# A change to a kernel

A Trainium2 kernel in raw Bass. Each change is traced through the code before it is run; then its result is given, and at the end why.

## The inputs

The reference program's inputs, by name, type and shape:

~~~text
x: float32 [6250, 160]
src: int32 [206250]
dst: int32 [206250]
edge_attr_16: float32 [206250, 16]
edge_attr_4: float32 [206250, 4]
edge_attr_64: float32 [206250, 64]
L0_gnn_gamma_s: float32 [64]
L0_gnn_beta_s: float32 [64]
L0_gnn_gamma_v: float32 [32]
L0_gnn_Ws_src: float32 [64, 64]
L0_gnn_Wv_src: float32 [32, 32]
L0_gnn_Ws_dst: float32 [64, 64]
L0_gnn_Wv_dst: float32 [32, 32]
L0_gnn_W_rbf: float32 [16, 224]
L0_gnn_W_alpha: float32 [96, 64]
L0_gnn_alpha_dot: float32 [1, 4, 16]
L0_gnn_Ws_val: float32 [96, 64]
L0_gnn_Wv_val: float32 [128, 32]
L0_gnn_Wg: float32 [64, 32]
L0_gnn_w2_ss: float32 [64]
L0_gnn_w2_sv: float32 [64]
L0_gnn_w2_vs: float32 [32]
L0_gnn_w2_vv0: float32 [32]
L0_gnn_w2_vv1: float32 [32]
L0_gnn_Ws_vlin: float32 [96, 64]
L0_gnn_Wv_vlin: float32 [128, 32]
L0_gnn_Wps: float32 [64, 64]
L0_gnn_Wpv: float32 [32, 32]
L1_gnn_si_w0: float32 [64, 64]
L1_gnn_si_w1: float32 [32, 32]
L1_gnn_lin1_w0: float32 [64, 64]
L1_gnn_lin1_w1: float32 [32, 32]
L1_gnn_tp_weight: float32 [64, 224]
L1_gnn_lin2_w0: float32 [96, 64]
L1_gnn_lin2_w1: float32 [96, 32]
~~~

## The kernel

This version passes the check below. Parts that the changes do not touch are left out, as marked.

~~~python
from contextlib import ExitStack
import concourse.bass as bass
from concourse import mybir
import numpy as np
ALU = mybir.AluOpType
ACT = mybir.ActivationFunctionType
AX = mybir.AxisListType.X
F32 = mybir.dt.float32
I32 = mybir.dt.int32
P = 128
NODES = 6250
EDGES = 206250
CS, CV, H, AS, AV, NB = 64, 32, 4, 16, 8, 16
V3 = 3 * CV
C = CS + V3
BLOCKS = -(-NODES // P)
SUPER = -(-EDGES // 512) + (-(-EDGES // 512)) % 2
STEPS = SUPER + BLOCKS - 1
SCANG = -(-SUPER * 4 // P)
SCANT = SCANG * P
WY = 224
BIG = 1.5e38
FAR = 1 << 20
EPS = 1e-5
STEPS += STEPS % 2
# ... lines 26 to 33 stand in the diff
    ("l2s", 96, 64), ("l2v", 96, 32),
]
PLACE, PACKW = {}, 0
for _name, _rows, _cols in PACK:
# ... lines 38 to 62 stand in the diff
def gnn(nc, io):
    tab_src = nc.dram_tensor("tab_src", [BLOCKS * P, C], F32).ap()
# ... lines 65 to 67 left out
    with ExitStack() as top:
        pack = top.enter_context(nc.sbuf_tensor("pack_sb", [P, PACKW], F32))
# ... lines 70 to 73 left out
        yy = top.enter_context(nc.sbuf_tensor("yy", [P, 4 * SUPER], F32))
        psum = top.enter_context(nc.psum_tensor("psum", [P, 8, 512], F32))
        banks = [psum[:, i, :] for i in range(8)]
        g = dict(psum=psum, pack=pack, nodes=nodes, block128=block128, step_s=step_s, step_b=step_b, banks=banks, yy=yy,
                 tab_src=tab_src, tab_dst=tab_dst, tab_conv=tab_conv, h_dram=h_dram, io=io)
        def w(name):
            rows, at, cols = PLACE[name]
            return pack[0:rows, at:at + cols]
# ... lines 82 to 85 left out
            g["alpha"] = mid.enter_context(nc.sbuf_tensor("alpha", [P, SCANT, H], F32))
# ... lines 87 to 95 left out
def constants(nc, g):
    w, io, pack = g["w"], g["io"], g["pack"]
    scaled = [("m1_0", "k1_0", None), ("m1_1", "k1_1", None), ("m2_0", "k2_0", "r2_0"), ("m2_1", "k2_1", "r2_1"),
              ("m2_2", "k2_2", "r2_2")]
    plain = [("ts1", CS ** -0.5), ("tv1", CV ** -0.5),
             ("l2s", (CS + CV) ** -0.5 / 10.0), ("l2v", (CS + CV) ** -0.5 / 10.0)]
    with ExitStack() as ctx:
        sdst = ctx.enter_context(nc.sbuf_tensor("sdst", [P, 4], I32))
# ... lines 104 to 109 left out
        dotw = ctx.enter_context(nc.sbuf_tensor("dotw", [P, CS], F32))
        dots = ctx.enter_context(nc.sbuf_tensor("dots", [P, H], F32))
# ... lines 112 to 115 left out
        summed = ctx.enter_context(nc.semaphore("const_summed"))
        with nc.Block() as block:
# ... lines 118 to 124 left out
            def _(dve):
                links = [0]
                def link(ins):
                    links[0] += 1
                    ins.then_inc(chain, 1)
                    dve.wait_ge(chain, links[0])
# ... lines 131 to 135 left out
                    ins = dve.tensor_scalar(begun[:, c, :], w("count"), start2[:, c:c + 1], None, ALU.is_ge)
                link(ins)
                for name, const, factor in scaled:
                    if factor:
                        ins = dve.tensor_scalar(w(name), w(name), w(const), w(factor), ALU.mult, ALU.mult)
                    else:
# ... lines 142 to 157 stand in the diff
                link(dve.tensor_copy(s_f[:, :], g["banks"][0][:, 0:STEPS]))
                link(dve.tensor_tensor(b_f[:, :], w("count"), s_f[:, :], ALU.subtract))
# ... lines 160 to 169 left out
def node_tables(nc, g, tag, values, ts, tv, scales, outputs, base):
    w, banks = g["w"], g["banks"]
    with ExitStack() as ctx:
        def sb(name, shape):
            return ctx.enter_context(nc.sbuf_tensor(f"{tag}_{name}", shape, F32))
        def sem(name):
            return ctx.enter_context(nc.semaphore(f"{tag}_{name}"))
        width = outputs[0].shape[1]
        turn = width - CS
# ... lines 179 to 181 left out
        picked, turned, kept, mapped, summed, added = (sem(x) for x in ("picked", "turned", "kept", "mapped", "summed", "added"))
# ... lines 183 to 242 left out
                def body(t):
                    sp.wait_ge(summed, t.n + 1)
                    for o, table in enumerate(outputs):
                        sp.dma_start(table.rearrange("(b p) c -> b p c", p=P)[bass.ds(t.n, 1), :, :].rearrange("a p c -> (a p) c"),
                                     out[t.slot][:, o, :]).then_inc(stored[t.slot], 16)
# ... lines 248 to 266 left out
                def link(ins):
                    links[0] += 1
                    ins.then_inc(chain, 1)
                    dve.wait_ge(chain, links[0])
# ... lines 271 to 298 left out
def attention_edges(nc, g):
    w, psum, banks, io = g["w"], g["psum"], g["banks"], g["io"]
    with ExitStack() as ctx:
        def sb(name, shape, dt=F32):
# ... lines 303 to 342 stand in the diff
        minus = banks[7][:, 0:384].rearrange("p (k x c) -> p k x c", k=4, x=3)
# ... lines 344 to 350 stand in the diff
            return min(x, count * SUPER) if isinstance(x, int) else x
        with nc.Block() as block:
            @block.sync
            def _(sp):
                def body(m):
                    t = m + 4
                    if t.inside(SUPER):
# ... lines 358 to 395 stand in the diff
                dve.memset(g["alpha"][:, 4 * SUPER:SCANT, :], 0.0).then_inc(filled, 1)
                dve.wait_ge(filled, 1)
# ... lines 398 to 400 left out
                def body(m):
                    t = m
                    if t.inside(SUPER):
                        v = comps(msg[:, :, CS:C])
                        dve.wait_ge(summed, t.n + 1)
                        dve.wait_ge(ya_done, t.n + 1)
                        wait(dve, cross_done, t.n)
                        wait(dve, dot_done, t.n)
                        wait(dve, rest_done, t.n - 2)
                        for d, out in enumerate((diag[:, :, 0:3, :], plus[:, :, :, :], minus)):
                            ins = dve.tensor_tensor(out, v, cyclic(ya, d), ALU.mult)
                        ins.then_inc(outer_done, 1)
                    t = m + -2
                    if t.inside(SUPER):
# ... lines 415 to 421 stand in the diff
                    if t.inside(SUPER):
                        dve.wait_ge(outer_done, t.n + 1)
                        wait(dve, first_done, t.n)
                        dve.tensor_tensor(cross[:, :, 2::-2, :], plus[:, :, 0:2, :], minus[:, :, 1:3, :], ALU.subtract)
# ... lines 426 to 434 stand in the diff
                            .then_inc(spread, 1)
# ... lines 436 to 441 stand in the diff
                        wait(dve, pe_turned, 3 * t.n - 3)
                        dve.tensor_tensor(out[:, :, 0:384 - P].rearrange("p k (a c) -> p k a c", c=CS)[:, :, 0:4:3, :],
                                          b_w[:, :, 0:P].rearrange("p k (a c) -> p k a c", a=2),
# ... lines 445 to 453 left out
                    if t.inside(SUPER):
                        here = gated[t.slot4]
                        dve.wait_ge(gate_done, t.n + 1)
                        dve.wait_ge(yb_done, t.n + 1)
                        wait(dve, rest_done, t.n)
                        dve.wait_ge(cross_done, last(t.n + 3, 1))
# ... lines 460 to 477 stand in the diff
                        wait(dve, first_done, t.n)
                        wait(dve, outer_done, t.n)
                        dve.tensor_tensor(msg[:, :, :], gsrc[t.slot4][:, :, :], gdst[t.slot4][:, :, :], ALU.add).then_inc(summed, 1)
                    t = m + -2
                    if t.inside(SUPER):
# ... lines 483 to 493 stand in the diff
                        dve.wait_ge(yc_done, t.n + 1)
                        wait(dve, values_done, t.n)
                        dve.tensor_tensor(comps(path2[:, :, :]),
                                          values[t.slot][:, :, V3:P].unsqueeze(2).to_broadcast(three),
                                          yc.unsqueeze(3).to_broadcast(three), ALU.mult).then_inc(path2_done, 1)
# ... lines 499 to 506 stand in the diff
                        dve.tensor_tensor(hout[t.slot4][:, :, CS:C], path2[:, :, :], values[t.slot][:, :, 0:V3], ALU.add)\
                            .then_inc(values_done, 1)
# ... lines 509 to 521 stand in the diff
                    lo, rows = P * b, V3 if b == 2 else P
                    for k in range(4):
                        ins = pe.transpose(b_t[b % 2][0:rows, P * k:P * k + P], first[t.slot][:, k, lo:lo + rows], w("ident"))
                    ins.then_inc(pe_turned, 1)
                def turn2(t, b):
                    for k in range(4):
                        if b < 2:
                            what = second[t.slot][:, k, P * b:P * b + P]
                        else:
                            what = gated[t.slot4][:, k, 8:12, :].rearrange("p b c -> p (b c)")
                        ins = pe.transpose(b_t[(b + 1) % 2][:, P * k:P * k + P], what, w("ident"))
                    ins.then_inc(pe_turned2, 1)
                def maps(t, half):
# ... lines 535 to 543 stand in the diff
                    for i in range(2):
                        e = slice(P * (2 * half + i), P * (2 * half + i) + P)
# ... lines 546 to 549 left out
                def body(m):
# ... lines 551 to 565 stand in the diff
                    if t.inside(SUPER):
                        values_of(t, 1)
                    t = m + -1
                    if t.inside(SUPER):
                        pe.wait_ge(kept, 3 * t.n + 3)
# ... lines 571 to 577 stand in the diff
                    t = m + 1
                    if t.inside(SUPER):
# ... lines 580 to 606 stand in the diff
                    act.activation(first_t[b][0:rows, :], b_t[b % 2][0:rows, :], ACT.Copy).then_inc(kept, 1)
                def keep2(t, b):
                    act.wait_ge(pe_turned2, 3 * t.n + b + 1)
                    act.activation(second_t[b][:, :], b_t[(b + 1) % 2][:, :], ACT.Copy).then_inc(kept2, 1)
                def keep_values(t, half):
                    ks = slice(2 * half, 2 * half + 2)
                    act.wait_ge(pe_values, 2 * t.n + half + 1)
                    act.activation(values[t.slot][:, ks, :], b_h[:, :, 0:P], ACT.Copy)
                    act.activation(hout[t.slot4][:, ks, 0:CS], b_h[:, :, P:192], ACT.Copy).then_inc(values_kept, 1)
                def body(m):
# ... lines 617 to 624 stand in the diff
                        wait(act, stored[t.slot4], 16 * t.quarter)
# ... lines 626 to 631 stand in the diff
                        keep_values(t, 1)
# ... lines 633 to 665 stand in the diff
        def sb(name, shape, dt=F32):
            return ctx.enter_context(nc.sbuf_tensor(f"sm_{name}", shape, dt))
        def sem(name):
            return ctx.enter_context(nc.semaphore(f"sm_{name}"))
        logit = sb("logit", [P, H, SCANT])
# ... lines 671 to 678 left out
        first = sb("first", [P, 2, H])
        loaded, turned, kept, chain, ended, swapped, carried, returned, shifted, exped, back, back_kept = (
            sem(x) for x in ("loaded", "turned", "kept", "chain", "ended", "swapped", "carried", "returned",
                             "shifted", "exped", "back", "back_kept"))
# ... lines 683 to 724 left out
                def link(ins):
                    links[0] += 1
                    ins.then_inc(chain, 1)
                    dve.wait_ge(chain, links[0])
# ... lines 729 to 757 left out
    for sem, value in free:
        wait(sp, sem, value)
    for out, src, sem in loads:
        sp.dma_start(out, src[bass.ds(s, 1)].rearrange("a p c -> (a p) c")).then_inc(sem, 16)
def attention_aggregate(nc, g):
    w, banks, io, agg = g["w"], g["banks"], g["io"], g["agg"]
    W = C + H
    with ExitStack() as ctx:
        def sb(name, shape, dt=F32):
            return ctx.enter_context(nc.sbuf_tensor(f"ag_{name}", shape, dt))
        def sem(name):
            return ctx.enter_context(nc.semaphore(f"ag_{name}"))
        idx = [sb(f"idx{u}", [P, 8], I32) for u in range(8)]
        val = [sb(f"val{u}", [P, 4, C]) for u in range(8)]
# ... lines 772 to 775 left out
        nodes_in, zeroed, hot_done, weighted, ex_done, summed, added = (sem(x) for x in (
            "nodes_in", "zeroed", "hot_done", "weighted", "ex_done", "summed", "added"))
# ... lines 778 to 782 left out
                def body(t):
                    step_loads(sp, t, g["step_s"], ((weighted, t.n - 7), (hot_done, t.n - 7)),
                               ((idx[t.slot8][:, :], io["eidx"], loaded[t.slot8]),
                                (val[t.slot8][:, :, :].rearrange("p k c -> p (k c)"), g["h_dram"], loaded[t.slot8])))
# ... lines 787 to 806 left out
                def body(t):
                    s = act.value_load(g["step_s"][0:1, bass.ds(t.n, 1)], min_val=0, max_val=SUPER - 1)
                    ex = g["alpha"][:, bass.ds(4 * s, 4), :]
                    wait(act, weighted, t.n - 3)
                    wait(act, summed, t.n - 3)
                    act.activation(wide[t.slot4][:, :, :].rearrange("p k (x h) -> p k x h", h=H),
                                   ex.unsqueeze(2).to_broadcast([P, 4, 3, H]), ACT.Copy)
                    act.activation(exval[t.slot4][:, :, C:W], ex, ACT.Copy).then_inc(ex_done, 1)
# ... lines 815 to 839 left out
                def body(t):
                    pe.wait_ge(hot_done, t.n + 1)
                    pe.wait_ge(weighted, t.n + 1)
                    pe.wait_ge(ex_done, t.n + 1)
                    wait(pe, added, t.n - 3)
                    for k in range(4):
                        ins = pe.matmul(banks[t.slot4][:, 0:W], hot[t.slot4][:, k, :], exval[t.slot4][:, k, :],
                                        start=(k == 0), stop=(k == 3))
                    ins.then_inc(summed, 1)
                loop(pe, body, 0, STEPS, STEPS)
def node_update(nc, g, tag, columns, pick, chunks, base, factor):
    w, banks = g["w"], g["banks"]
# ... lines 852 to 854 left out
        picked, turned, kept, mapped, added = (ctx.enter_context(nc.semaphore(f"{tag}_{x}")) for x in (
            "picked", "turned", "kept", "mapped", "added"))
# ... lines 857 to 861 left out
                def body(m):
                    t = m + 1
                    if t.inside(BLOCKS):
                        wait(dve, turned, t.n - 1)
                        pick(dve, row[t.slot], t.n).then_inc(picked, 1)
                    t = m
                    if t.inside(BLOCKS):
                        there = base[:, bass.ds(t.n, 1), :].rearrange("p a c -> p (a c)")
                        dve.wait_ge(mapped, t.n + 1)
                        dve.scalar_tensor_tensor(there, there, factor, b_o[t.slot][:, 0:C], ALU.mult, ALU.add).then_inc(added, 1)
# ... lines 872 to 893 left out
                def body(t):
                    act.wait_ge(turned, t.n + 1)
                    wait(act, mapped, t.n - 1)
                    act.activation(feat[t.slot][0:tall, :, :].rearrange("p i q -> p (i q)"), b_t[t.slot][0:tall, 0:P * len(chunks)],
                                   ACT.Copy).then_inc(kept, 1)
# ... lines 899 to 925 left out
    w, psum, banks, io, agg = g["w"], g["psum"], g["banks"], g["io"], g["agg"]
    WW = 224
    with ExitStack() as ctx:
        def sb(name, shape, dt=F32):
            return ctx.enter_context(nc.sbuf_tensor(f"ce_{name}", shape, dt))
        def sem(name):
            return ctx.enter_context(nc.semaphore(f"ce_{name}"))
        idx_ring = sb("idx", [P, 8, 8], I32)
        idx = [idx_ring[:, u] for u in range(8)]
# ... lines 935 to 943 left out
        diag, plus = sb("diag", [P, 4, 3, CV]), sb("plus", [P, 4, 3, CV])
        cross, dot = sb("cross", [P, 4, 3, CV]), sb("dot", [P, 4, CV])
        loaded, gathered = ([sem(f"{x}{u}") for u in range(8)] for x in ("loaded", "gathered"))
        may_gather, zeroed, raw_done, outer_done, cross_done, plain_done, turned_y, dot_done, prod_done = (sem(x) for x in (
            "may_gather", "zeroed", "raw_done", "outer_done", "cross_done", "plain_done", "turned_y", "dot_done", "prod_done"))
        scaled, weights, summed, added = (sem(x) for x in ("scaled", "weights", "summed", "added"))
        b_w = [psum[:, 2 * u:2 * u + 2, :].rearrange("p b (k c) -> p (b k) c", k=2)[:, :, 0:WW] for u in range(2)]
        b_a = [banks[4 + u][:, 0:384] for u in range(2)]
        minus = banks[6][:, 0:384].rearrange("p (k x c) -> p k x c", k=4, x=3)
        yp = [banks[6][:, 384 + 24 * u:408 + 24 * u].rearrange("p (k j) -> p k j", k=4) for u in range(2)]
        iota = banks[7][:, 0:P]
        def comps(x):
            return x.rearrange("p k (x c) -> p k x c", c=CV)
# ... lines 957 to 959 left out
                def body(t):
                    step_loads(sp, t, g["step_s"], ((scaled, t.n - 7), (weights, t.n - 7), (plain_done, t.n - 7)),
                               ((idx[t.slot8][:, :], io["eidx"], loaded[t.slot8]),
                                (y[t.slot8][:, :, :].rearrange("p k j -> p (k j)"), io["ey6"], loaded[t.slot8]),
                                (query[t.slot8][:, :], io["query"], loaded[t.slot8])))
# ... lines 965 to 967 left out
                def body(t):
                    pool.wait_ge(loaded[t.slot8], 48 * (t.eighth + 1))
                    wait(pool, outer_done, t.n - 7)
                    pool.sem_inc(may_gather, 1)
                    for k in range(4):
                        pool.indirect_dma_start(node[t.slot8][:, k, :], None, g["tab_conv"],
                                                bass.IndirectOffsetOnAxis(ap=idx[t.slot8][:, k:k + 1], axis=0))\
                            .then_inc(gathered[t.slot8], 16)
# ... lines 976 to 1074 left out
def conv_output(nc, g):
# ... lines 1076 to 1081 left out
    with nc.semaphore("out_stored") as stored:
# ... lines 1083 to 1089 left out
def lay_pack(i):
    W = {name: np.zeros((rows, cols), np.float32) for name, rows, cols in PACK}
    L0 = {k[7:]: np.asarray(v) for k, v in i.items() if k.startswith("L0_gnn_")}
# ... lines 1093 to 1097 left out
    W["sidx"][:] = np.arange(4 * P).reshape(4, P).T
    W["ts0"][:, :CS], W["ts0"][:, CS:] = L0["Ws_src"], L0["Ws_dst"]
# ... lines 1100 to 1116 stand in the diff
    W["m2_2"][0:32, 64:96], W["m2_2"][64:96, 64:96] = Wvv[0:32], Wvv[32:64]
    W["m2_2"][32:64, 0:32], W["m2_2"][96:128, 32:64] = Wvv[96:128], Wvv[96:128]
# ... lines 1119 to 1125 left out
    for x in range(3):
        r, place = slice(CV * x, CV * x + CV), CV * ((x + 2) % 3)
# ... lines 1128 to 1138 left out
    for name, (rows, at, cols) in PLACE.items():
        out[0:rows, at:at + cols] = W[name].reshape(rows, cols)
    return out
def lay_inputs(i):
# ... lines 1143 to 1149 left out
    eidx = both.transpose(0, 3, 1, 2).reshape(SUPER, P, 8)
    far = np.array([FAR], dst.dtype)
    sdst = np.concatenate([far, dst[512::512], np.repeat(far, 512 - SUPER)]).reshape(4, P).T
    no = np.array([-1], dst.dtype)
# ... lines 1154 to 1161 stand in the diff
    right = np.concatenate([y0, np.ones_like(rbf)], 2).reshape(SUPER, 64, 256)
# ... lines 1163 to 1169 stand in the diff
    import numpy as _np
# ... lines 1171 to 1174 left out
    arrays, io = {}, {}
    for name, a in lay_inputs(inputs).items():
        a = _np.ascontiguousarray(a)
        arrays[f"in_{name}"] = a
        io[name] = nc.dram_tensor(f"in_{name}", a.shape, _mybir.dt.from_np(a.dtype), kind="ExternalInput").ap()
    io["out"] = nc.dram_tensor("out_nodes", (P, BLOCKS, C), F32, kind="ExternalOutput").ap()
# ... lines 1181 to 1185 left out
~~~

## The check

Each version is built for the chip and then run in the instruction-level simulator with its race detector on. The run must end, and the outputs must be finite and agree with the reference within bounds. A version can fail by a data race, a semaphore race, a deadlock, NaN or inf, wrong values, a read of memory that it has not written, or a refusal by the build. The simulator fills memory that was never written with NaN and refuses most reads of bytes that still belong to an earlier tile. The race detector takes semaphore waits and drains, with what follows from them, as order. Queue order serves between TensorE's matmuls and transposes, except in the row-tile case below; on another engine it does not order a compute instruction's write after an earlier compute instruction's read, whatever the distance. It also counts as data races, when nothing orders them, two engines on one PSUM bank and 32-partition quadrant, reads included; two matmuls from different row tiles of one tiling mode into one bank and quadrant; and two Pool instructions in which different Q7 cores both read or both write the same 16 partitions, the cores being counted from each operand's start partition. A wait on an engine's compute instruction covers its earlier compute instructions. Most reads of SBUF or PSUM bytes last written under another tensor's name are refused, padding included.

## Change 1, to the kernel above

~~~diff
--- before.py
+++ after.py
@@ -26,8 +26,8 @@
 PACK = [
     ("ident", 128, 128), ("ones", 128, 128), ("iota", 128, 128), ("count", 128, STEPS), ("sidx", 128, 4),
     ("ts0", 64, 128), ("tv0", 96, 192), ("gamma_s", 64, 1), ("beta_s", 64, 1), ("gamma_v", 96, 1),
-    ("wy", 128, WY), ("m1_0", 128, 196), ("m1_1", 128, 96), ("m1_2", 96, 96), ("val_t", 64, 128),
-    ("wg", 64, 32), ("adot", 128, 64), ("m2_0", 128, 96), ("m2_1", 128, 96), ("m2_2", 128, 96),
+    ("wy", 64, WY), ("m1_0", 128, 200), ("m1_1", 128, 96), ("m1_2", 96, 96), ("val_t", 64, 128),
+    ("wg", 64, 32), ("adot", 128, 72), ("m2_0", 128, 96), ("m2_1", 128, 96), ("m2_2", 128, 96),
     ("r2_0", 128, 1), ("r2_1", 128, 1), ("r2_2", 128, 1), ("k1_0", 128, 1), ("k1_1", 128, 1),
     ("k2_0", 128, 1), ("k2_1", 128, 1), ("k2_2", 128, 1), ("wps", 64, 64), ("wpv", 96, 96),
     ("ts1", 64, 128), ("tv1", 96, 192), ("tp", 128, 224),
@@ -38,25 +38,25 @@
     PLACE[_name] = (_rows, PACKW, _cols)
     PACKW += _cols
 class At:
-    def __init__(self, n, eighth, slot8):
-        self.n, self.eighth, self.slot8 = n, eighth, slot8
-        self.quarter, self.slot4 = 2 * eighth + slot8 // 4, slot8 % 4
-        self.half, self.slot = 4 * eighth + slot8 // 2, slot8 % 2
-        self.pair, self.odd = slot8 // 2, slot8 % 2
+    def __init__(self, n, turn, place, size):
+        self.n, self.turn, self.place, self.size = n, turn, place, size
+        self.quarter, self.slot4 = turn * (size // 4) + place // 4, place % 4
+        self.half, self.slot = turn * (size // 2) + place // 2, place % 2
+        self.eighth, self.slot8 = turn, place
     def __add__(self, d):
-        return At(self.n + d, self.eighth + (self.slot8 + d) // 8, (self.slot8 + d) % 8)
+        return At(self.n + d, self.turn + (self.place + d) // self.size, (self.place + d) % self.size, self.size)
     def inside(self, count):
         return not isinstance(self.n, int) or 0 <= self.n < count
-def loop(eng, body, first, last, count):
+def loop(eng, body, first, last, count, size=8):
     lo = 8
-    hi = (count - 8) // 8 * 8
+    hi = (count - 8) // size * size
     for m in range(first, lo):
-        body(At(m, m // 8, m % 8))
-    with eng.Fori(lo // 8, hi // 8) as i:
-        for u in range(8):
-            body(At(8 * i + u, i, u))
+        body(At(m, m // size, m % size, size))
+    with eng.Fori(lo // size, hi // size) as i:
+        for u in range(size):
+            body(At(size * i + u, i, u, size))
     for m in range(hi, last):
-        body(At(m, m // 8, m % 8))
+        body(At(m, m // size, m % size, size))
 def wait(eng, sem, value):
     if not isinstance(value, int) or value > 0:
         eng.wait_ge(sem, value)
@@ -142,16 +142,20 @@
                         ins = dve.tensor_scalar(w(name), w(name), w(const), None, ALU.mult)
                 for name, const in plain:
                     ins = dve.tensor_scalar(w(name), w(name), const, None, ALU.mult)
-                link(dve.tensor_scalar(w("adot"), w("adot"), 0.8, None, ALU.mult))
+                dots_of = w("adot").rearrange("p (h a) -> p h a", a=18)[:, :, 0:AS]
+                link(dve.tensor_scalar(dots_of, dots_of, 0.8, None, ALU.mult))
                 at = PLACE["tp"][1]
                 for a, b, const in ((128, 160, 2 ** -0.5), (160, 192, 0.5), (192, 224, 3 ** -0.5)):
                     ins = dve.tensor_scalar(pack[:, at + a:at + b], pack[:, at + a:at + b], const, None, ALU.mult)
                 link(ins)
                 dve.wait_ge(summed, 1)
-                dve.tensor_scalar(w("m1_0")[:, 128:160], g["banks"][1][:, 0:32], w("k1_0"), None, ALU.mult)
-                link(dve.tensor_tensor(dotw[:, :], w("m1_0")[:, 0:CS], w("adot"), ALU.mult))
+                dve.tensor_scalar(w("m1_0")[:, 136:168], g["banks"][1][:, 0:32], w("k1_0"), None, ALU.mult)
+                heads = w("m1_0")[:, 0:72].rearrange("p (h a) -> p h a", a=18)
+                link(dve.tensor_tensor(dotw[:, :].rearrange("p (h a) -> p h a", a=AS), heads[:, :, 0:AS], dots_of, ALU.mult))
                 link(dve.tensor_reduce(dots[:, :], dotw[:, :].rearrange("p (h a) -> p h a", a=AS), AX, ALU.add))
-                link(dve.tensor_scalar(w("m1_0")[:, 160:164], dots[:, :], 0.25, None, ALU.mult))
+                for at, const in ((AS, 0.25), (AS + 1, -0.25)):
+                    ins = dve.tensor_scalar(heads[:, :, at], dots[:, :], const, None, ALU.mult)
+                link(ins)
                 yy4 = yraw[:, :, :]
                 link(dve.tensor_tensor(ysq[:, :, :], yy4[:, :, 1:4], yy4[:, :, 1:4], ALU.mult))
                 link(dve.tensor_reduce(g["yy"][:, :], ysq[:, :, :], AX, ALU.add))
@@ -303,40 +307,41 @@
             return ctx.enter_context(nc.sbuf_tensor(f"ae_{name}", shape, dt))
         def sem(name):
             return ctx.enter_context(nc.semaphore(f"ae_{name}"))
-        idx = [sb(f"idx{u}", [P, 2, 8], I32) for u in range(4)]
-        y_pair = [sb(f"y{u}", [P, 2, 4, 6]) for u in range(4)]
-        y = [y_pair[u // 2][:, u % 2, :, :] for u in range(8)]
+        idx = [sb(f"idx{u}", [P, 8], I32) for u in range(4)]
+        y_early = [sb(f"y_early{u}", [P, 4, 6]) for u in range(4)]
+        y_late = [sb(f"y_late{u}", [P, 4, 6]) for u in range(4)]
+        yy = [sb(f"yy{u}", [P, 4]) for u in range(2)]
         gsrc = [sb(f"gsrc{u}", [P, 4, C]) for u in range(4)]
         gdst = [sb(f"gdst{u}", [P, 4, C]) for u in range(4)]
-        rin_both = [sb(f"rin{u}", [P, 512]) for u in range(2)]
-        rin = [rin_both[u // 2][64 * (u % 2):64 * (u % 2) + 64, :] for u in range(4)]
-        rbfy_both = sb("rbfy", [P, 256])
-        rbfy = [rbfy_both[64 * u:64 * u + 64, :] for u in range(2)]
+        rin = [sb(f"rin{u}", [64, 512]) for u in range(4)]
+        rbfy = [sb(f"rbfy{u}", [64, 256]) for u in range(2)]
         msg = sb("msg", [P, 4, C])
         diag, plus = sb("diag", [P, 4, 4, CV]), sb("plus", [P, 4, 3, CV])
         cross, dot = sb("cross", [P, 4, 3, CV]), sb("dot", [P, 4, CV])
         first = [sb(f"first{u}", [P, 4, 352]) for u in range(2)]
-        mapped = [sb(f"mapped{u}", [P, 4, 196]) for u in range(2)]
+        mapped = [sb(f"mapped{u}", [P, 4, 200]) for u in range(2)]
         spare = g["nodes"][:, :, :].rearrange("p b c -> p (b c)")
         gated = [spare[:, 1664 * u:1664 * u + 1664].rearrange("p (k b c) -> p k b c", k=4, c=CV) for u in range(4)]
         second = [sb(f"second{u}", [P, 4, 256]) for u in range(2)]
-        scored, logit = sb("scored", [P, 4, CS]), sb("logit", [P, 16])
+        scored, bent = sb("scored", [P, 4, 72]), sb("bent", [P, 4, CV])
+        logit = [sb(f"logit{u}", [P, 16]) for u in range(2)]
         path2 = sb("path2", [P, 4, V3])
         values = [sb(f"values{u}", [P, 4, P]) for u in range(2)]
         hout = [sb(f"hout{u}", [P, 4, C]) for u in range(4)]
         first_t = [sb(f"first_t{b}", [P, 512]) for b in range(3)]
         second_t = [sb(f"second_t{b}", [P, 512]) for b in range(3)]
-        idx_in, y_in, rin_in, gathered = ([sem(f"{x}{u}") for u in range(4)] for x in ("idx_in", "y_in", "rin_in", "gathered"))
+        idx_in, early_in, late_in, rin_in, gathered = ([sem(f"{x}{u}") for u in range(4)] for x in (
+            "idx_in", "early_in", "late_in", "rin_in", "gathered"))
         stored = [sem(f"stored{u}") for u in range(4)]
         filled, may_gather = sem("filled"), sem("may_gather")
         ya_done, yb_done, yc_done, summed, spread, outer_done, cross_done, dot_done, first_done = (sem(x) for x in (
             "ya_done", "yb_done", "yc_done", "summed", "spread", "outer_done", "cross_done", "dot_done", "first_done"))
-        gate_done, outer2_done, rest_done, scored_done, logit_done, alpha_done, path2_done, values_done = (sem(x) for x in (
-            "gate_done", "outer2_done", "rest_done", "scored_done", "logit_done", "alpha_done", "path2_done", "values_done"))
+        gate_done, outer2_done, bent_done, rest_done, scored_done, logit_done, path2_done, values_done = (sem(x) for x in (
+            "gate_done", "outer2_done", "bent_done", "rest_done", "scored_done", "logit_done", "path2_done", "values_done"))
         pe_weights, pe_turned, pe_mapped, pe_turned2, pe_values = (sem(x) for x in (
             "pe_weights", "pe_turned", "pe_mapped", "pe_turned2", "pe_values"))
-        kept, mapped_kept, scaled, kept2, values_kept = (sem(x) for x in (
-            "kept", "mapped_kept", "scaled", "kept2", "values_kept"))
+        kept, mapped_kept, scaled, kept2, values_kept, yy_kept, logit_kept = (sem(x) for x in (
+            "kept", "mapped_kept", "scaled", "kept2", "values_kept", "yy_kept", "logit_kept"))
         b_w = psum[:, 0:2, :].rearrange("p b (k c) -> p (b k) c", c=256)[:, :, 0:WY]
         b_t, b_m = banks[2:4], psum[:, 4:6, :]
         b_h = banks[6].rearrange("p (k c) -> p k c", c=256)
@@ -344,7 +349,7 @@
         ya = banks[7][:, 384:404].rearrange("p (k j) -> p k j", k=4)
         yb = banks[7][:, 404:424].rearrange("p (k j) -> p k j", k=4)
         yc = banks[7][:, 424:436].rearrange("p (k j) -> p k j", k=4)
-        adot = banks[7][:, 436:436 + CS]
+        adot = banks[7][:, 436:508]
         def comps(x):
             return x.rearrange("p k (x c) -> p k x c", c=CV)
         def last(x, count):
@@ -358,38 +363,42 @@
                         wait(sp, spread, t.n - 3)
                         sp.dma_start(rin[t.slot4][:, :], io["rin"][t.n]).then_inc(rin_in[t.slot4], 16)
                     t = m + 6
-                    if t.inside(SUPER) and t.odd == 0:
-                        wait(sp, summed, t.n - 6)
-                        sp.dma_start(idx[t.pair][:, :, :], io["eidx2"][t.half].rearrange("p (a c) -> p a c", a=2))\
-                            .then_inc(idx_in[t.pair], 16)
+                    if t.inside(SUPER):
+                        wait(sp, gathered[t.slot4], 128 * t.quarter)
+                        sp.dma_start(idx[t.slot4][:, :], io["eidx"][t.n]).then_inc(idx_in[t.slot4], 16)
                     t = m + 2
-                    if t.inside(SUPER) and t.odd == 0:
-                        wait(sp, yc_done, t.n - 6)
-                        wait(sp, scaled, t.n - 6)
-                        sp.dma_start(y_pair[t.pair][:, :, :, :].rearrange("p a k j -> p (a k j)"), io["ey2"][t.half])\
-                            .then_inc(y_in[t.pair], 16)
+                    if t.inside(SUPER):
+                        wait(sp, yb_done, t.n - 3)
+                        sp.dma_start(y_early[t.slot4][:, :, :].rearrange("p k j -> p (k j)"), io["ey6"][t.n])\
+                            .then_inc(early_in[t.slot4], 16)
+                    t = m + -1
+                    if t.inside(SUPER):
+                        wait(sp, yc_done, t.n - 3)
+                        wait(sp, scaled, t.n - 3)
+                        sp.dma_start(y_late[t.slot4][:, :, :].rearrange("p k j -> p (k j)"), io["ey6"][t.n])\
+                            .then_inc(late_in[t.slot4], 16)
                     t = m + -5
                     if t.inside(SUPER):
                         sp.wait_ge(values_done, t.n + 1)
                         sp.dma_start(g["h_dram"][t.n].rearrange("p (k c) -> p k c", k=4), hout[t.slot4][:, :, :])\
                             .then_inc(stored[t.slot4], 16)
-                loop(sp, body, -6, SUPER + 5, SUPER)
+                loop(sp, body, -6, SUPER + 5, SUPER, 4)
                 for u in range(4):
                     sp.wait_ge(stored[u], 16 * (SUPER // 4))
             @block.gpsimd
             def _(pool):
                 def body(t):
-                    pool.wait_ge(idx_in[t.pair], 16 * (t.eighth + 1))
+                    pool.wait_ge(idx_in[t.slot4], 16 * (t.quarter + 1))
                     wait(pool, summed, t.n - 3)
                     pool.sem_inc(may_gather, 1)
                     for k in range(4):
                         pool.indirect_dma_start(gsrc[t.slot4][:, k, :], None, g["tab_src"],
-                                                bass.IndirectOffsetOnAxis(ap=idx[t.pair][:, t.odd, k:k + 1], axis=0))\
+                                                bass.IndirectOffsetOnAxis(ap=idx[t.slot4][:, k:k + 1], axis=0))\
                             .then_inc(gathered[t.slot4], 16)
                         pool.indirect_dma_start(gdst[t.slot4][:, k, :], None, g["tab_dst"],
-                                                bass.IndirectOffsetOnAxis(ap=idx[t.pair][:, t.odd, 4 + k:5 + k], axis=0))\
+                                                bass.IndirectOffsetOnAxis(ap=idx[t.slot4][:, 4 + k:5 + k], axis=0))\
                             .then_inc(gathered[t.slot4], 16)
-                loop(pool, body, 0, SUPER, SUPER)
+                loop(pool, body, 0, SUPER, SUPER, 4)
             @block.vector
             def _(dve):
                 dve.tensor_copy(adot, w("adot"))
@@ -415,7 +424,7 @@
                         dve.wait_ge(mapped_kept, 2 * t.n + 2)
                         wait(dve, scaled, t.n - 3)
                         wait(dve, outer2_done, t.n - 3)
-                        dve.tensor_tensor(gated[t.slot4][:, :, 0:8:2, :], comps(mapped[t.slot][:, :, 68:196]),
+                        dve.tensor_tensor(gated[t.slot4][:, :, 0:8:2, :], comps(mapped[t.slot][:, :, 72:200]),
                                           gated[t.slot4][:, :, 12:13, :].to_broadcast([P, 4, 4, CV]), ALU.mult)\
                             .then_inc(gate_done, 1)
                     t = m
@@ -426,9 +435,9 @@
                         dve.tensor_tensor(cross[:, :, 1, :], plus[:, :, 2, :], minus[:, :, 0, :], ALU.subtract).then_inc(cross_done, 1)
                     t = m + 1
                     if t.inside(SUPER):
-                        dve.wait_ge(y_in[t.pair], 16 * (t.eighth + 1))
+                        dve.wait_ge(early_in[t.slot4], 16 * (t.quarter + 1))
                         wait(dve, outer_done, t.n)
-                        dve.tensor_copy(ya, y[t.slot8][:, :, 1:6]).then_inc(ya_done, 1)
+                        dve.tensor_copy(ya, y_early[t.slot4][:, :, 1:6]).then_inc(ya_done, 1)
                         dve.wait_ge(rin_in[t.slot4], 16 * (t.quarter + 1))
                         wait(dve, pe_weights, t.n - 1)
                         dve.tensor_tensor(rbfy[t.slot][:, :], rin[t.slot4][:, 0:256], rin[t.slot4][:, 256:512], ALU.mult)\
@@ -436,6 +445,7 @@
                     t = m
                     if t.inside(SUPER):
                         out = first[t.slot]
+                        wait(dve, bent_done, t.n - 2)
                         dve.tensor_reduce(dot[:, :, :], diag[:, :, 0:3, :].rearrange("p k x c -> p k c x"), AX, ALU.add)\
                             .then_inc(dot_done, 1)
                         dve.wait_ge(pe_weights, t.n + 1)
@@ -460,18 +470,20 @@
                         dve.wait_ge(dot_done, last(t.n + 3, 1))
                         for d, out in enumerate((diag[:, :, 0:3, :], plus[:, :, :, :], minus)):
                             dve.tensor_tensor(out, here[:, :, 0:6:2, :], cyclic(yb, d), ALU.mult)
-                        dve.tensor_tensor(diag[:, :, 3, :], here[:, :, 6, :],
-                                          g["yy"][:, bass.ds(4 * t.n, 4)].unsqueeze(2).to_broadcast([P, 4, CV]), ALU.mult)\
-                            .then_inc(outer2_done, 1)
+                        dve.wait_ge(yy_kept, t.n + 1)
+                        wait(dve, bent_done, t.n)
+                        dve.tensor_tensor(bent[:, :, :], here[:, :, 6, :], yy[t.slot][:, :].unsqueeze(2).to_broadcast([P, 4, CV]),
+                                          ALU.mult).then_inc(outer2_done, 1)
                     t = m + -1
                     if t.inside(SUPER):
-                        dve.wait_ge(y_in[t.pair], 16 * (t.eighth + 1))
+                        dve.wait_ge(early_in[t.slot4], 16 * (t.quarter + 1))
                         wait(dve, outer2_done, t.n)
-                        dve.tensor_copy(yb, y[t.slot8][:, :, 1:6]).then_inc(yb_done, 1)
+                        dve.tensor_copy(yb, y_early[t.slot4][:, :, 1:6]).then_inc(yb_done, 1)
                     t = m + -4
                     if t.inside(SUPER):
+                        dve.wait_ge(late_in[t.slot4], 16 * (t.quarter + 1))
                         wait(dve, path2_done, t.n)
-                        dve.tensor_copy(yc, y[t.slot8][:, :, 2:5]).then_inc(yc_done, 1)
+                        dve.tensor_copy(yc, y_late[t.slot4][:, :, 2:5]).then_inc(yc_done, 1)
                     t = m + 1
                     if t.inside(SUPER):
                         dve.wait_ge(gathered[t.slot4], 128 * (t.quarter + 1))
@@ -483,11 +495,11 @@
                         rest = second[t.slot]
                         dve.wait_ge(outer2_done, t.n + 1)
                         wait(dve, pe_turned2, 3 * t.n - 3)
+                        dve.wait_ge(first_done, last(t.n + 3, 1))
                         dve.tensor_tensor(gated[t.slot4][:, :, 9:12:2, :], plus[:, :, 0:2, :], minus[:, :, 1:3, :],
                                           ALU.subtract)
                         dve.tensor_tensor(rest[:, :, 0:CV], plus[:, :, 2, :], minus[:, :, 0, :], ALU.subtract)
-                        dve.tensor_reduce(rest[:, :, 224:256], diag[:, :, :, :].rearrange("p k x c -> p k c x"), AX, ALU.add)\
-                            .then_inc(rest_done, 1)
+                        dve.tensor_reduce(dot[:, :, :], diag[:, :, :, :].rearrange("p k x c -> p k c x"), AX, ALU.add).then_inc(rest_done, 1)
                     t = m + -4
                     if t.inside(SUPER):
                         dve.wait_ge(values_kept, 2 * t.n + 2)
@@ -499,8 +511,10 @@
                     t = m + -2
                     if t.inside(SUPER):
                         wait(dve, logit_done, t.n)
-                        dve.tensor_tensor(scored[:, :, :], mapped[t.slot][:, :, 0:CS], adot.unsqueeze(1).to_broadcast([P, 4, CS]),
+                        dve.tensor_tensor(scored[:, :, :], mapped[t.slot][:, :, 0:72], adot.unsqueeze(1).to_broadcast([P, 4, 72]),
                                           ALU.mult).then_inc(scored_done, 1)
+                        dve.wait_ge(rest_done, t.n + 1)
+                        dve.tensor_tensor(second[t.slot][:, :, 224:256], dot[:, :, :], bent[:, :, :], ALU.add).then_inc(bent_done, 1)
                     t = m + -4
                     if t.inside(SUPER):
                         dve.wait_ge(path2_done, t.n + 1)
@@ -509,13 +523,10 @@
                     t = m + -2
                     if t.inside(SUPER):
                         dve.wait_ge(scored_done, t.n + 1)
-                        wait(dve, alpha_done, t.n)
-                        dve.tensor_reduce(logit[:, :], scored[:, :, :].rearrange("p k (h a) -> p (k h) a", a=AS), AX, ALU.add)\
+                        wait(dve, logit_kept, t.n - 1)
+                        dve.tensor_reduce(logit[t.slot][:, :], scored[:, :, :].rearrange("p k (h a) -> p (k h) a", a=18), AX, ALU.add)\
                             .then_inc(logit_done, 1)
-                        dve.wait_ge(logit_done, t.n + 1)
-                        dve.tensor_tensor(g["alpha"][:, bass.ds(4 * t.n, 4), :], mapped[t.slot][:, :, CS:68],
-                                          logit[:, :].rearrange("p (k h) -> p k h", h=H), ALU.add).then_inc(alpha_done, 1)
-                loop(dve, body, -1, SUPER + 4, SUPER)
+                loop(dve, body, -1, SUPER + 4, SUPER, 4)
             @block.tensor
             def _(pe):
                 def turn(t, b):
@@ -535,9 +546,9 @@
                     wait(pe, mapped_kept, 2 * t.n + half)
                     for i in range(2):
                         e = slice(P * (2 * half + i), P * (2 * half + i) + P)
-                        pe.matmul(b_m[:, i, 0:196], first_t[0][:, e], w("m1_0"), start=True, stop=False)
-                        pe.matmul(b_m[:, i, 196:292], first_t[1][:, e], w("m1_1"), start=False, stop=False)
-                        ins = pe.matmul(b_m[:, i, 164:260], first_t[2][0:V3, e], w("m1_2"), start=False, stop=True)
+                        pe.matmul(b_m[:, i, 0:200], first_t[0][:, e], w("m1_0"), start=True, stop=False)
+                        pe.matmul(b_m[:, i, 200:296], first_t[1][:, e], w("m1_1"), start=False, stop=False)
+                        ins = pe.matmul(b_m[:, i, 168:264], first_t[2][0:V3, e], w("m1_2"), start=False, stop=True)
                     ins.then_inc(pe_mapped, 1)
                 def values_of(t, half):
                     wait(pe, values_kept, 2 * t.n + half)
@@ -551,15 +562,16 @@
                     t = m + -1
                     if t.inside(SUPER):
                         pe.wait_ge(first_done, t.n + 1)
-                        for b in range(2):
-                            wait(pe, kept2, 3 * t.n - 7 + b)
-                            turn(t, b)
+                        wait(pe, kept2, 3 * t.n - 7)
+                        turn(t, 0)
                     t = m + -4
                     if t.inside(SUPER):
                         pe.wait_ge(kept2, 3 * t.n + 3)
                         values_of(t, 0)
                     t = m + -1
                     if t.inside(SUPER):
+                        wait(pe, kept2, 3 * t.n - 6)
+                        turn(t, 1)
                         pe.wait_ge(kept, 3 * t.n + 1)
                         turn(t, 2)
                     t = m + -4
@@ -571,7 +583,7 @@
                         maps(t, 0)
                     t = m + -3
                     if t.inside(SUPER):
-                        pe.wait_ge(rest_done, t.n + 1)
+                        pe.wait_ge(bent_done, t.n + 1)
                         pe.wait_ge(scaled, t.n + 1)
                         pe.wait_ge(kept, last(3 * t.n + 8, 3))
                         turn2(t, 0)
@@ -580,27 +592,29 @@
                         pe.wait_ge(spread, t.n + 1)
                         wait(pe, first_done, t.n)
                         for k in (0, 2, 1, 3):
-                            q, e = 64 * t.slot + 32 * (k // 2), P * (k % 2)
-                            ins = pe.matmul(b_w[:, k, :], rbfy_both[q:q + 32, e:e + P], w("wy")[q:q + 32, :], start=True, stop=True)
+                            q, e = 32 * (k // 2), P * (k % 2)
+                            ins = pe.matmul(b_w[:, k, :], rbfy[t.slot][q:q + 32, e:e + P], w("wy")[q:q + 32, :], start=True, stop=True)
                         ins.then_inc(pe_weights, 1)
+                    t = m + -3
+                    if t.inside(SUPER):
+                        pe.wait_ge(kept, last(3 * t.n + 9, 3))
+                        turn2(t, 1)
                     t = m + -1
                     if t.inside(SUPER):
                         maps(t, 1)
                     t = m + -3
                     if t.inside(SUPER):
-                        pe.wait_ge(kept, last(3 * t.n + 9, 3))
-                        turn2(t, 1)
                         pe.wait_ge(kept2, 3 * t.n + 1)
                         turn2(t, 2)
-                loop(pe, body, -1, SUPER + 4, SUPER)
+                loop(pe, body, -1, SUPER + 4, SUPER, 4)
             @block.scalar
             def _(act):
                 def keep_maps(t, half):
                     ks = slice(2 * half, 2 * half + 2)
                     act.wait_ge(pe_mapped, 2 * t.n + half + 1)
-                    act.activation(mapped[t.slot][:, ks, 0:CS], b_m[:, :, 0:CS], ACT.Relu)
-                    act.activation(gated[t.slot4][:, ks, 8:13:2, :], comps(b_m[:, :, CS:160]), ACT.Sigmoid)
-                    act.activation(mapped[t.slot][:, ks, CS:196], b_m[:, :, 160:292], ACT.Copy).then_inc(mapped_kept, 1)
+                    act.activation(mapped[t.slot][:, ks, 0:72], b_m[:, :, 0:72], ACT.Relu)
+                    act.activation(gated[t.slot4][:, ks, 8:13:2, :], comps(b_m[:, :, 72:168]), ACT.Sigmoid)
+                    act.activation(mapped[t.slot][:, ks, 72:200], b_m[:, :, 168:296], ACT.Copy).then_inc(mapped_kept, 1)
                 def keep1(t, b):
                     rows = V3 if b == 2 else P
                     act.wait_ge(pe_turned, 3 * t.n + b + 1)
@@ -617,8 +631,7 @@
                     t = m + -1
                     if t.inside(SUPER):
                         wait(act, pe_mapped, 2 * t.n)
-                        for b in range(2):
-                            keep1(t, b)
+                        keep1(t, 0)
                     t = m + -4
                     if t.inside(SUPER):
                         wait(act, values_done, t.n - 1)
@@ -626,6 +639,7 @@
                         keep_values(t, 0)
                     t = m + -1
                     if t.inside(SUPER):
+                        keep1(t, 1)
                         keep1(t, 2)
                     t = m + -4
                     if t.inside(SUPER):
@@ -633,33 +647,39 @@
                     t = m + -1
                     if t.inside(SUPER):
                         wait(act, gate_done, t.n - 1)
-                        wait(act, alpha_done, t.n - 1)
+                        wait(act, logit_done, t.n - 1)
                         wait(act, pe_turned2, 3 * t.n - 9)
                         keep_maps(t, 0)
                     t = m + -3
                     if t.inside(SUPER):
                         wait(act, pe_values, 2 * t.n)
                         keep2(t, 0)
+                        act.wait_ge(logit_done, t.n + 1)
+                        act.activation(g["alpha"][:, bass.ds(4 * t.n, 4), :].rearrange("p k h -> p (k h)"), logit[t.slot][:, :], ACT.Copy)\
+                            .then_inc(logit_kept, 1)
                     t = m + -1
                     if t.inside(SUPER):
-                        keep_maps(t, 1)
+                        wait(act, outer2_done, t.n - 1)
+                        act.activation(yy[t.slot][:, :], g["yy"][:, bass.ds(4 * t.n, 4)], ACT.Copy).then_inc(yy_kept, 1)
                     t = m + -3
                     if t.inside(SUPER):
                         keep2(t, 1)
                     t = m + -2
                     if t.inside(SUPER):
                         act.wait_ge(gate_done, t.n + 1)
-                        act.wait_ge(y_in[t.pair], 16 * (t.eighth + 1))
+                        act.wait_ge(late_in[t.slot4], 16 * (t.quarter + 1))
                         wait(act, pe_turned2, 3 * t.n - 3)
                         for k in range(4):
                             ins = act.activation(second[t.slot][:, k, 32:224].rearrange("p (b c) -> p b c", c=CV), gated[t.slot4][:, k, 0:12:2, :],
-                                                 ACT.Identity,
-                                                 scale=y[t.slot8][:, k, 0:1])
+                                                 ACT.Identity, scale=y_late[t.slot4][:, k, 0:1])
                         ins.then_inc(scaled, 1)
                     t = m + -3
                     if t.inside(SUPER):
                         keep2(t, 2)
-                loop(act, body, 0, SUPER + 4, SUPER)
+                    t = m + -1
+                    if t.inside(SUPER):
+                        keep_maps(t, 1)
+                loop(act, body, 0, SUPER + 4, SUPER, 4)
 def segment_softmax(nc, g):
     w, banks, io, alpha = g["w"], g["banks"], g["io"], g["alpha"]
     with ExitStack() as ctx:
@@ -1100,17 +1120,19 @@
     W["ts1"][:, :CS], W["ts1"][:, CS:] = L1["lin1_w0"], L1["si_w0"]
     rbf = L0["W_rbf"]
     ss, sv, vs, vv0, vv1 = rbf[:, :64], rbf[:, 64:128], rbf[:, 128:160], rbf[:, 160:192], rbf[:, 192:224]
-    for lo in (0, 32, 64, 96):
+    for lo in (0, 32):
         W["wy"][lo:lo + 16, 0:64], W["wy"][lo:lo + 16, 192:224] = ss, vs
         W["wy"][lo + 16:lo + 32, 64:128], W["wy"][lo + 16:lo + 32, 128:160], W["wy"][lo + 16:lo + 32, 160:192] = sv, vv0, vv1
     for name in ("gamma_s", "beta_s"):
         W[name][:, 0] = L0[name]
     val, vval = L0["Ws_val"], L0["Wv_val"]
-    W["m1_0"][0:96, 0:64], W["m1_0"][0:96, 64:128], W["m1_0"][96:128, 164:196] = L0["W_alpha"], val, vval[96:128]
+    W["m1_0"][0:96, 72:136], W["m1_0"][96:128, 168:200] = val, vval[96:128]
+    for h in range(H):
+        W["m1_0"][0:96, 18 * h:18 * h + AS] = L0["W_alpha"][:, AS * h:AS * h + AS]
+        W["adot"][:, 18 * h:18 * h + AS], W["adot"][:, 18 * h + AS], W["adot"][:, 18 * h + AS + 1] = L0["alpha_dot"][0, h], 1, -1
     W["m1_1"][0:32, 0:32], W["m1_1"][32:64, 32:64], W["m1_1"][64:128, 64:96] = vval[96:128], vval[96:128], vval[0:64]
     W["val_t"][:, 0:96] = val.T
     W["wg"][:] = L0["Wg"]
-    W["adot"][:] = L0["alpha_dot"].reshape(1, 64)
     Wsv, Wvv = L0["Ws_vlin"], L0["Wv_vlin"]
     W["m2_0"][0:32, 0:32] = Wvv[96:128]
     W["m2_1"][0:32, 0:32], W["m2_1"][32:96, 32:96], W["m2_1"][96:128, 32:96] = Wvv[64:96], Wsv[0:64], Wsv[64:96]
@@ -1154,8 +1176,6 @@
     dst3 = np.stack([dst_all, np.concatenate([no, dst_all[:-1]]), np.concatenate([dst_all[1:], no])]).reshape(3, P, SCANT)
     y = np.pad(np.asarray(i["edge_attr_4"]), ((0, E - EDGES), (0, 0))).reshape(SUPER, 512, 4)
     ey6 = y.reshape(SUPER, 4, P, 4)[..., [0, 1, 2, 3, 1, 2]].transpose(0, 2, 1, 3).reshape(SUPER, P, 24)
-    def pairs(a):
-        return a.reshape(SUPER // 2, 2, P, -1).transpose(0, 2, 1, 3).reshape(SUPER // 2, P, -1)
     rbf = np.pad(np.asarray(i["edge_attr_16"]), ((0, E - EDGES), (0, 0))).reshape(SUPER, 2, 256, 16).transpose(0, 1, 3, 2)
     y0 = np.broadcast_to(y[:, :, 0].reshape(SUPER, 2, 1, 256), rbf.shape)
     left = np.concatenate([rbf, rbf], 2).reshape(SUPER, 64, 256)
@@ -1163,7 +1183,7 @@
     query = np.pad(np.asarray(i["edge_attr_64"]), ((0, E - EDGES), (0, 0))).reshape(SUPER, 2, 256, 64)
     query = query.transpose(0, 1, 3, 2).reshape(SUPER, P, 256)
     return dict(
-        pack=lay_pack(i), x=x, eidx=eidx, eidx2=pairs(eidx), ey6=ey6, sdst=sdst, dst3=dst3, ey2=pairs(ey6),
+        pack=lay_pack(i), x=x, eidx=eidx, ey6=ey6, sdst=sdst, dst3=dst3,
         rin=np.concatenate([left, right], 2), yall=y.reshape(4 * SUPER, P, 4).transpose(1, 0, 2),
         query=query)
 def kernel(**inputs):
~~~

### Trace

1. The hunks, in order.
   - PACK: `wy` to 64 rows, `m1_0` to 200 columns, `adot` to 72.
   - `At`/`loop`: group size as a parameter.
   - constants: `adot`/`m1_0` columns in four heads of 18, with two extra columns each.
   - attention buffers: `idx` per step, `y_early`/`y_late`, `yy`, 64-row `rin`/`rbfy`, `mapped` 200, `scored` 72, `bent`, `logit` in two slots, new semaphores.
   - `adot` at 436:508 of bank 7.
   - SP and Pool: waits and rings.
   - Vector: `bent` takes over from `diag[:, :, 3, :]`, `yy` copy, logit without the alpha add.
   - Tensor: order of `turn`, `turn2`, `maps`; row tiles 0 and 32.
   - Scalar: alpha and `yy` copies, `keep_maps(t, 1)` last.
   - host: `wy`, `m1_0`, `adot` layouts; `eidx2`/`ey2` removed.

2. Loop. SUPER is 403 rounded up to 404. With size 4, `hi = (404 - 8) // 4 * 4` = 396 and `Fori(lo // size, hi // size)` runs i = 2 to 98, so n covers 8 to 395. The prologue ends at 7 and the tail starts at 396. For n = 13, turn = 3 and place = 1, so quarter 3, slot4 1, slot 1. `At.__add__` with d = -4 gives turn 2, place 1. Final `stored` is 16 * 101, one per step of each slot. This closes.

3. Weight layout. `m1_0` holds heads in 0:72, val in 72:136, the gate product in 136:168 and vval in 168:200. The outputs are 0:200, 200:296 and 168:264, and `keep_maps` splits at 72 and 168. 168:296 is 128 columns, matching `mapped[..., 72:200]`. Head columns 16 and 17 hold +0.25 and -0.25 of the dot, with `adot` weights 1 and -1, so relu(x) - relu(-x) = x restores the linear part. The 0.8 goes to `[:, :, 0:AS]` only. 296 fp32 fit one bank. `adot` ends at 508, below 512. Values agree.

4. Row tiles of `wy`. k = 0,1 use q = 0 and write bank 0; k = 2,3 use q = 32 and write bank 1 (c = 256, two per bank). Do different row tiles meet in one bank? No: each bank belongs to one row tile in every step. The second `start=True` in a bank clears bits, not data, as the Trainium skill's PSUM page states. Operands agree, since `wy` carries rows 0 to 63. This closes.

5. Transposes. In trip m, `turn(m-1, 0)` writes b_t[0], last used by `turn2(m-4, 1)`; the wait 3n-7 with n = m-1 equals 3(m-4)+2, exactly `keep2(m-4, 1)`. `turn(t, 1)` waits 3n-6, which is `keep2(m-4, 2)`. `turn2(m-3, 0)` waits kept 3n+8, which is `keep1(m-1, 1)`; `turn2(t, 1)` waits 3n+9, which is `keep1(m-1, 2)`. `turn2(t, 2)` waits kept2 3n+1. Banks are handed over correctly. In the tail `last` caps the counts.

6. Could the new Scalar order deadlock? Scalar runs `keep_maps(t,0)`, `keep2(0)`, alpha, `yy`, `keep2(1)`, scale, `keep2(2)`, `keep_maps(t,1)`. Tensor runs `maps(0)`, `turn2(0)`, weights, `turn2(1)`, `maps(1)`, `turn2(2)`. `maps(t,1)` needs mapped_kept 2n+1, given by `keep_maps(t,0)`; `turn2(2)` needs only `keep2(0)`. The scale for m-2 needs gate m-2, whose `keep_maps(m-2,1)` ended trip m-1. The alpha copy for m-3 needs logit m-3, issued in Vector trip m-1. No cycle appears.

7. SP rings. idx(n) overwrites idx(n-4) after `gathered` reaches 128 * quarter, eight full increments of 16 for every earlier use. `y_early` n waits yb_done n-3, covering step n-4 and its earlier `ya`. `y_late` waits both yc_done and scaled at n-3. SP at m asks for yb of m-2, issued in Vector trip m-1. These close.

8. `yy`, `bent`, `dot` and `logit`.
   - `yy[m-1]` is rewritten after outer2_done n-1, which is `outer2(m-3)`, the last reader of that slot. Vector reads yy(m-2) after yy_kept n+1.
   - `bent` is rewritten after bent_done n.
   - `dot` is rewritten by the first reduce after bent_done n-2 (n = m, so step m-3), and by the second after first_done n+3, which is first(m).
   - `logit[slot]` waits logit_kept n-1, so step n-2 has been copied.
   - The `second` columns 224:256 are written after the same trip's wait on pe_turned2 3n-3.
   
   Ordering holds in all four.

9. What does the second reduce read? The removed lines were `dve.tensor_tensor(diag[:, :, 3, :], here[:, :, 6, :], ...)`, the only printed write of the fourth plane of `diag` (still `[P, 4, 4, CV]`). The remaining writers are both `diag[:, :, 0:3, :]`: the outer for t = m and the outer2 for t = m-2. The reduce, however, is `dve.tensor_reduce(dot[:, :, :], diag[:, :, :, :].rearrange("p k x c -> p k c x"), AX, ALU.add)`, so it sums x = 0 to 3 including plane 3, while `bent` is added separately afterwards.

10. Does anything else fill plane 3? Three lines, 398 to 400, of the Vector prologue are left out. The body uses `three` and `cyclic`, which no printed line in the attention section defines, so a list and a two-line function would fill that gap. No diff line touches it. In the version before, the multiply filled plane 3 before each reduce, so a memset there would have had no purpose. Nothing printed writes it.

11. First trips: for t = 0 the reduce runs in trip m = 2, after outer2_done 1. It reads 4 x 32 fp32 per partition in plane 3 that no instruction has written under the name `ae_diag`. Those bytes either hold an earlier phase's tensor, whose read is refused, or were never written and are NaN. No wait or schedule alters this.

12. Remaining places. The Scalar alpha copy into `g["alpha"]` covers 4n to 4n+3, while the Vector memset covers 4*SUPER on, so they are disjoint. All engines touching bank 7 here are Vector only. New Scalar copies are SBUF to SBUF and legal.

13. Ranking. Step 9's read of `diag[:, :, 3, :]` is certain on every schedule and met in the first reduce of the second stage; no other fault was found. It should appear as a read of memory never written, or still another tensor's. The forecast is a failure of the unwritten-read kind.

Verdict before the run: it reads memory that it has not written, or goes out of bounds (chance of passing: 4 in 100).

### Result

The version read memory that it had not written, or went out of bounds.

~~~text
RuntimeError: Attempt to read data for sbuf tensor ae_diag (id: 67) accessed memory that's potentially conflicting with
  - ln0_square (line 257, 
~~~

## Trying a fix

Step 9 found it. The cut message names `ae_diag` and bytes conflicting with `ln0_square`, an earlier tensor of line 257. The change moved plane 3's product into `bent`. The second reduce must stop at plane 2, as the first one does; refilling plane 3 would count the term twice.

~~~diff
--- before.py
+++ after.py
@@ -500,5 +500,5 @@
                                           ALU.subtract)
                         dve.tensor_tensor(rest[:, :, 0:CV], plus[:, :, 2, :], minus[:, :, 0, :], ALU.subtract)
-                        dve.tensor_reduce(dot[:, :, :], diag[:, :, :, :].rearrange("p k x c -> p k c x"), AX, ALU.add).then_inc(rest_done, 1)
+                        dve.tensor_reduce(dot[:, :, :], diag[:, :, 0:3, :].rearrange("p k x c -> p k c x"), AX, ALU.add).then_inc(rest_done, 1)
                     t = m + -4
                     if t.inside(SUPER):
~~~

Planes 0 to 2 are written by the outer products before `outer2_done`, and the `bent` add supplies the fourth term once, so the sum is complete and nothing unwritten is read. No wait, count or allocation moves. The remaining risk is a race or a deadlock that the early refusal hid; the recounted handovers of `dot`, `bent`, `logit` and `mapped` hold, so a pass is likely. Chance of passing: 86 in 100.

The patched version passed the check.

The run confirms that the three-plane reduce removes the refusal and that the check finds no second fault behind it; the patched version was not run on a chip. The patch cures the fault and gives up no overlap and no part of the change. Plane 3 of `diag` is now unused by any printed line, yet `sb("diag", [P, 4, 4, CV])` still allocates it; that line could shrink to three planes.

## Why change 1 failed

The check's stated rule decides the case: most reads of bytes last written under another tensor's name are refused, and this reduce's read of `ae_diag` was. Before the change, the multiply into `diag[:, :, 3, :]`, ordered by `outer2_done`, filled that plane ahead of the second reduce.

A chip would be harmed: by the code, stale bytes would be summed into `dot`, then into `second`, the values and `h_dram` (not run).

The trace in hindsight. Step 9 decided it, by setting the two `0:3` writers against the four-plane reduce once the multiply was gone. Step 11 placed the first bad read at t = 0, m = 2 and left open whether the bytes were an earlier tensor's or never written; the message settles that for an earlier tensor. Step 10 rested partly on left-out lines, guessing that they define `three` and `cyclic`; the refusal shows that they did not fill plane 3. The recounts hold: SUPER 404, the loop over n = 8 to 395, and the bank handovers 3n-7, 3n-6, 3n+8 and 3n+9. The trace named no second fault, and the patched version passed without one.

To carry over. When a change moves one term out of a shared buffer into its own, check every read that still spans the old buffer: a full slice such as `diag[:, :, :, :]` keeps reading the plane whose only writer was removed unless the shape or the slice shrinks too.
